# A change to a kernel

A Trainium2 kernel in raw Bass for eight cores. Each change is traced through the code before it is run; then its result is given, and at the end why.

## The inputs

From the reference program:

~~~python
kernel_name = 'mk_recurrent_d1_jaxref_1024_bf49bd'
def setup_inputs(seed: int = 0):
    np.random.seed(seed)
    _w = jnp.asarray
    def _L0_attn_setup():
        import jax, jax.numpy as jnp
        import numpy as np
        EPS = float(np.finfo(np.float32).eps)
        SEQ_LEN = 2048
        NUM_HEADS = 16
        DIM_EMB = 1024
        DIM_HEAD = DIM_EMB // NUM_HEADS
        DIM_K = DIM_EMB
        BATCH = 2
        def cosine_positional_encoding(seq_len, dim):
            idx = jnp.arange(seq_len, dtype=jnp.float32)
            scale = 1.0 / (10000.0 ** (jnp.arange(0, dim, 2, dtype=jnp.float32) / dim) + EPS)
            ang = idx[:, None] * scale[None, :]
            return jnp.stack([jnp.sin(ang), jnp.cos(ang)], axis=-1).reshape(seq_len, dim)
        key = jax.random.key(seed)
        ks = jax.random.split(key, 5)
        s = DIM_EMB ** (-0.5)
        return {'x': jax.random.normal(ks[0], (BATCH, SEQ_LEN, DIM_EMB), dtype=jnp.float32), 'Wq': jax.random.normal(ks[1], (DIM_EMB, DIM_EMB), dtype=jnp.float32) * s, 'Wk': jax.random.normal(ks[2], (DIM_EMB, DIM_EMB), dtype=jnp.float32) * s, 'Wv': jax.random.normal(ks[3], (DIM_EMB, DIM_EMB), dtype=jnp.float32) * s, 'Wo': jax.random.normal(ks[4], (DIM_EMB, DIM_EMB), dtype=jnp.float32) * s}
    _L0_attn_in = _L0_attn_setup()
    def _L0_ffn_setup():
        import jax, jax.numpy as jnp
        import numpy as np
        DIM = 1024
        HIDDEN = 3072
        SCALE = 1.0 / 127.0
        def _dequant(w_int, dtype):
            return w_int.astype(dtype) * jnp.asarray(SCALE, dtype)
        key = jax.random.key(seed)
        k_x, k_g, k_u, k_d = jax.random.split(key, 4)
        x = jax.random.normal(k_x, (4, 2048, DIM), dtype=jnp.float32)
        w_gate = jax.random.randint(k_g, (HIDDEN, DIM), -127, 128, dtype=jnp.int32)
        w_up = jax.random.randint(k_u, (HIDDEN, DIM), -127, 128, dtype=jnp.int32)
        w_down = jax.random.randint(k_d, (DIM, HIDDEN), -127, 128, dtype=jnp.int32)
        return {'x': x, 'w_gate': w_gate, 'w_up': w_up, 'w_down': w_down}
    _L0_ffn_in = _L0_ffn_setup()
    _d = {
        "L0_attn_x": _L0_attn_in["x"],
        "L0_attn_Wq": _L0_attn_in["Wq"],
        "L0_attn_Wk": _L0_attn_in["Wk"],
        "L0_attn_Wv": _L0_attn_in["Wv"],
        "L0_attn_Wo": _L0_attn_in["Wo"],
        "L0_ffn_w_gate": _L0_ffn_in["w_gate"],
        "L0_ffn_w_up": _L0_ffn_in["w_up"],
        "L0_ffn_w_down": _L0_ffn_in["w_down"],
    }
    _x0 = _d["L0_attn_x"]
    _d["L0_attn_x"] = jax.random.normal(jax.random.fold_in(jax.random.key(seed), 1), (4, 4096, 1024), dtype=_x0.dtype)
    del _x0
    return _d
~~~

## The kernel

This version passes the check below. Parts that the changes do not touch are left out, as marked.

~~~python
import math
import numpy as np
import ml_dtypes
from contextlib import ExitStack
import concourse.bass as bass
import concourse.mybir as mybir
from concourse.bass_utils import run_bass_kernel_spmd
F32 = mybir.dt.float32
BF16 = mybir.dt.bfloat16
I32 = mybir.dt.int32
AF = mybir.ActivationFunctionType
ALU = mybir.AluOpType
AX = mybir.AxisListType
NB, S, E, NP, HID = 4, 4096, 1024, 8, 3072
EC = E // 128
HC = HID // 128
OWN = S // 2
NT = S // 128
OT = OWN // 128
NJ = 4
SM = 1.0 / math.sqrt(E)
SCLAMP = 1280.0
CG = 0.25 / 127.0 ** 3
NCORES = 2 * NB
def core_rows(t):
    tiles = np.arange(NT)
    rows = (tiles[:, None] * 128 + np.arange(128)[None, :])
    return rows[t::2].reshape(-1), rows[1 - t::2].reshape(-1)
def pos_table():
    EPS = float(np.finfo(np.float32).eps)
    idx = np.arange(S, dtype=np.float64)
    scale = 1.0 / (10000.0 ** (np.arange(0, 64, 2, dtype=np.float64) / 64.0) + EPS)
    ang = idx[:, None] * scale[None, :]
    return np.stack([np.sin(ang), np.cos(ang)], axis=-1).reshape(S, 64).astype(np.float32)
# ... lines 35 to 37 left out
    def columns(w, n):
        return w.reshape(EC, 128, E // n, n).transpose(2, 1, 0, 3)
    lanes = np.arange(E).reshape(NP, 2, 2, 32).transpose(0, 2, 1, 3).reshape(-1)
    def hidden(w):
        return w.reshape(HC, 128, EC, 128).transpose(0, 3, 2, 1)
# ... lines 43 to 69 left out
def block_steps(j):
    full = [s for m in range(4 * j) for s in (m, OT + m)]
    own, oth = 4 * j, OT + 4 * j
    return [[(s, 0, 512, 0, None)] for s in full] + [
        [(own, 0, 512, 0, 0)],
        [(oth, 0, 512, 0, 1)],
        [(own + 1, 128, 384, 0, 0), (oth + 3, 384, 128, 384, 1)],
        [(oth + 1, 128, 384, 0, 1), (own + 3, 384, 128, 384, 0)],
        [(own + 2, 256, 256, 0, 0), (oth + 2, 256, 256, 256, 1)]]
STEP = [(p, j, i, pieces) for p in range(NP) for j in range(NJ)
        for i, pieces in enumerate(block_steps(j))]
LEN = [len(block_steps(j)) for j in range(NJ)]
PAIR = sum(LEN)
NSTEP = len(STEP)
NBATCH = NSTEP // 2
PB = PAIR // 2
def is_first(k):
    return STEP[k][2] == 0
def is_last(k):
    return STEP[k][2] == LEN[STEP[k][1]] - 1
def block_of(k):
    return NJ * STEP[k][0] + STEP[k][1]
def masks_of(k):
    return [x for x in STEP[k][3] if x[4] is not None]
MASKED_BY = np.cumsum([len(masks_of(k)) for k in range(NSTEP)]).tolist()
SUMS = [[] for _ in range(NBATCH + 2)]
SUMMED_IN = {}
SUM_GROUP, _groups = {}, 0
for _k in range(NSTEP):
    if is_first(_k):
        _ks = list(range(_k, _k + LEN[STEP[_k][1]]))
        for _i in range(0, len(_ks), 2):
# ... lines 102 to 104 left out
            _groups += 1
        SUMMED_IN[_group[-1] // 2 + 2] = block_of(_k)
def parts(unit):
    return 1 if unit[0] in ("n", "b") else EC
def time_of(unit):
    return 0.109 if unit[0] == "v" else 0.216
def pair_units(p):
    kq = [("k", p, g) for g in range(8)] + [("q", p, g) for g in range(NJ)]
    out = []
    for i, u in enumerate(kq):
        out.append(u)
        if i % 4 == 3:
            out.append(("n", p, i // 4))
    return out + [("b", p, 0)]
def base_time(b):
    return 1.16 + 0.216 * len(SUMS[b])
def spread_pair(p, v_units):
# ... lines 122 to 125 left out
    after, open_unit = batches[0], None
    for b in batches:
# ... lines 128 to 132 left out
        while queue or v_units or open_unit:
            if open_unit is None:
                head = queue[0] if queue else None
                small = head is not None and head[0] in ("n", "b")
                if small and (b >= after or last):
                    FILL[b].append((queue.pop(0), 0, 1))
                    todo -= 0.216
                    after = b + 1
                    room -= 0.216
                    if ended and not last:
                        break
                    continue
                behind = head is not None and not small and \
                    1.0 - len(queue) / n_kq <= 1.12 * (1.0 - len(v_units) / max(1, n_v)) + 0.04
                if head is not None and not small and (behind or not v_units):
                    open_unit = [queue.pop(0), 0]
                elif v_units:
                    open_unit = [v_units.pop(0), 0]
                else:
                    break
            u, lo = open_unit
            n = parts(u) - lo if last else min(parts(u) - lo, max(0, round(room / time_of(u))))
            if n == 0:
                break
# ... lines 157 to 160 left out
            if open_unit[1] == parts(u):
                if u[0] in ("k", "q"):
                    after = b + 1
                open_unit, ended = None, True
    assert not queue and not v_units and open_unit is None
def spread_out(units, batches, starts):
    units, open_unit = list(units), None
    todo = sum(parts(u) * time_of(u) for u in units)
    for b in batches:
# ... lines 170 to 172 left out
        while units or open_unit:
# ... lines 174 to 177 left out
            u, lo = open_unit
            n = parts(u) - lo if last else min(parts(u) - lo, max(0, round(room / time_of(u))))
            if n == 0:
                break
# ... lines 182 to 185 left out
            if open_unit[1] == parts(u):
                open_unit = None
    assert not units and open_unit is None
FIRST = []
_v = [("v", 0, c) for c in range(NT)]
# ... lines 191 to 197 left out
FIRST = [(_u, 0, parts(_u)) for _u in FIRST]
FILL = [[] for _ in range(NBATCH)]
for _p in range(NP - 1):
    spread_pair(_p, [("v", _p // 2 + 1, c) for c in range(16 * (_p % 2), 16 * (_p % 2) + 16)]
                if _p < 6 else [])
STRIPS = True
END_B = PB * (NP - 1)
spread_out([("o", q, e) for q in range(3) for e in range(EC)][:3 * EC - 3],
           range(END_B + 9, NBATCH), [END_B + 9, END_B + 15, END_B + 26])
LATE = [(("o", 2, _e), 0, EC) for _e in range(EC - 3, EC)]
END = [(("o", 3, _e), 0, EC) for _e in range(EC)]
UNIT = {}
# ... lines 210 to 212 left out
N_FIRST = len(FIRST)
BANK, BEFORE, _last = [], [], {}
for _n in range(len(UNIT)):
    _bank = _n % 4 if _n < N_FIRST else _n % 2
    BANK.append(_bank)
    BEFORE.append(_last.get(_bank))
    _last[_bank] = _n
def kq_ready(p):
    return 1 + max(UNIT[("k", p, 7)], UNIT[("q", p, NJ - 1)])
def v_ready(p):
    return 1 + UNIT[("v", p // 2, NT - 1)]
GU = ([(0, 0), (1, 0)] + [(0, 1), (1, 1), (2, 0), (2, 1)]
      + [(0, 2), (1, 2), (2, 2), (3, 0), (3, 1), (3, 2)] + [(h, 3) for h in range(4)]
      + [(h, q) for h in range(4, HC) for q in range(4)])
GU_AT = {hq: u for u, hq in enumerate(GU)}
LN_OWN = {0: 1, 2: 2, 6: 3}
LN_AT = {g: 18 + 16 * (g - 4) for g in range(4, 8)}
def stats_after(u):
    return [4 * g + u - a for g, a in LN_AT.items() if 0 <= u - a < 4]
def norm_after(u):
    return [4 * g + u - a - 5 for g, a in LN_AT.items() if 0 <= u - a - 5 < 4]
def turn_after(u):
    return [4 * g + u - a - 6 for g, a in LN_AT.items() if 0 <= u - a - 6 < 4]
def build_program():
    nc = bass.Bass("TRN2", target_bir_lowering=False)
    d = {}
    for name, shape, dt in (
            ("x_own", [OWN, E], F32), ("x_oth", [OWN, E], F32), ("x_t", [E, OWN], F32),
            ("pos", [128, S], F32), ("masks", [128, 256], BF16), ("ident", [128, 128], BF16),
            ("ones", [128, 128], BF16), ("sel", [128, 4], F32), ("wqk", [NP, 128, 2 * E], F32),
            ("wv", [NP // 2, 128, 2 * E], F32), ("wo", [E, E], F32),
            ("wgu", [HC, 128, 2 * E], I32), ("wd", [EC, 128, HID], I32)):
        d[name] = nc.dram_tensor(name, shape, dt, kind="ExternalInput").ap()
    d["out_t"] = nc.dram_tensor("out_t", [E, OWN], F32, kind="ExternalOutput").ap()
    gsp = nc.dram_tensor("g_spill", [E, OWN], F32, kind="Internal").ap()
# ... lines 248 to 250 left out
    BASE = 16512
    XN, H = 0, 65536
    TA, WR, XR, NB_, SMALL = 163840, 172032, 188416, 204800, 208896
    def at(name, offset, shape, dt=BF16):
        return nc.alloc_sbuf_tensor_at(name, [128] + shape, dt, offset=BASE + offset)
    def halves(t, n):
        return t[:].rearrange("p (a b) -> p a b", a=n)
    xn = [halves(at(f"xn{i}", XN + 32768 * i, [EC * OWN]), EC) for i in range(2)]
    h = halves(at("h", H, [HC * OWN]), HC)
    xo = [at(f"xo{n}", H + 32768 + 4096 * n, [E], F32) for n in range(OT)]
    tg = [at(f"tg{i}", TA + 2048 * i, [512], F32) for i in range(2)]
    ag = [at(f"ag{i}", TA + 4096 + 2048 * i, [512], F32) for i in range(2)]
    wgu = [at(f"wgu{i}", WR + 4096 * i, [2 * E]) for i in range(4)]
    wd = [at(f"wd{i}", WR + 6144 * i, [HID]) for i in range(2)]
    xr = [at(f"xr{i}", XR + 4096 * i, [E], F32) for i in range(4)]
    xb_own = [at(f"xbo{i}", H + 16384 + 2048 * i, [E]) for i in range(8)]
    xb_oth = [at(f"xb{i}", NB_ + 2048 * i, [E]) for i in range(2)]
    ao = halves(at("ao", H, [NP * OWN]), NP)
    kk = [at(f"kk{i}", H + 32768 + 8192 * i, [S]) for i in range(2)]
    qq = [at(f"qq{i}", H + 49152 + 4096 * i, [OWN]) for i in range(2)]
    ex = [at(f"ex{i}", H + 57344 + 2048 * i, [1024]) for i in range(8)]
    vv = [halves(at(f"vv{i}", a, [NT * 256]), NT) for i, a in enumerate((H + 73728, TA))]
    un = [at(f"un{i}", WR + 8192 + 2048 * i, [512], F32) for i in range(2)]
    wv = [at(f"wv{i}", a, [2 * E]) for i, a in enumerate((WR + 12288, H + 90112))]
    pos = at("pos", XR, [S])
    den = [at(f"den{i}", XR + 8192 + 2048 * i, [512], F32) for i in range(2)]
    rs = at("rs", XR + 12288, [512], F32)
    sq = [at(f"sq{i}", a, [512]) for i, a in enumerate(
        (XR + 14336, XR + 15360, SMALL + 1376, SMALL + 2400))]
    wqk = at("wqk_s", NB_, [2 * E])
    wo = halves(at("wo_s", XN, [EC * E]), EC)
    os_ = [at(f"os{i}", XN + 16384 + 2048 * i, [512], F32) for i in range(8)]
    gs = [at(f"gs{i}", XN + 32768 + 2048 * i, [512], F32) for i in range(8)]
    xs = [at(f"xs{i}", XN + 49152 + 2048 * i, [512], F32) for i in range(8)]
    ident = at("ident_s", SMALL, [128])
    ones = at("ones_s", SMALL + 256, [128])
    masks = at("masks_s", SMALL + 512, [256])
    bias = at("bias", SMALL + 1024, [NP * NJ], F32)
    powers = at("powers", SMALL + 1152, [4], F32)
    norm = at("norm", SMALL + 1184, [4], F32)
    kall = at("kall", SMALL + 1216, [1], F32)
    spread = at("spread", SMALL + 1248, [12])
    sel = at("sel_s", SMALL + 1280, [4], F32)
    st = [at(f"st{i}", SMALL + 1376 + 64 * i, [12], F32) for i in range(8)]
    mv = [at(f"mv{i}", SMALL + 1888 + 32 * i, [8], F32) for i in range(2)]
    var = [at(f"var{i}", SMALL + 1952 + 32 * i, [4], F32) for i in range(2)]
    rstd = [at(f"rstd{i}", SMALL + 2016 + 32 * i, [4], F32) for i in range(2)]
    def x_tile(n):
        return xo[n] if n < OT else xr[n % 4]
    def xb_tile(n):
        return xb_own[n % 8] if n < OT else xb_oth[n % 2]
    def xn_group(g):
        return xn[g // 4][:, :, (g % 4) * 512:(g % 4 + 1) * 512]
    def xn_tile(n):
        return xn[n // OT][:, :, (n % OT) * 128:(n % OT + 1) * 128]
    with ExitStack() as top:
        e = top.enter_context
        def sem(name):
            return e(nc.semaphore(name))
        def sems(name, n):
            return [sem(f"{name}{i}") for i in range(n)]
        sc = [e(nc.psum_tensor(f"sc{i}", [128, 1024], F32)) for i in range(2)]
        av = e(nc.psum_tensor("av", [128, 512], F32))
        sm = e(nc.psum_tensor("sm", [128, 512], F32))
        pf = [e(nc.psum_tensor(f"pf{i}", [128, 512], F32)) for i in range(2)]
        gate = [sc[0][:, 0:512], sc[1][:, 0:512], av[:]]
        up = [sc[0][:, 512:1024], sc[1][:, 512:1024], sm[:]]
        turned = [pf[i][:].bitcast(BF16) for i in range(2)]
        bank = [pf[0], pf[1], av, sm]
        ident_landed, consts_landed = sem("ident_landed"), sem("consts_landed")
        powers_set = sem("powers_set")
        x_landed, xr_landed = sems("x_landed", OT), sems("xr_landed", 4)
        bn_done, stats_done, var_done, rstd_done = (sem("bn_done"), sem("stats_done"),
                                                    sem("var_done"), sem("rstd_done"))
        xn_done, turn_done, turn_read = sem("xn_done"), sem("turn_done"), sem("turn_read")
        wgu_landed, wd_landed = sems("wgu_landed", 4), sems("wd_landed", 2)
        gate_done, up_done, tanh_done = sem("gate_done"), sem("up_done"), sem("tanh_done")
        silu_done, h_done = sem("silu_done"), sem("h_done")
        down_done, tanh2_done, g_done = sem("down_done"), sem("tanh2_done"), sem("g_done")
        g_spilled = sems("g_spilled", 2)
        pos_landed, wqk_landed, wv_landed = sem("pos_landed"), sem("wqk_landed"), sems("wv_landed", 2)
        wo_landed = sem("wo_landed")
        fill_full, fill_read, sq_done = sem("fill_full"), sem("fill_read"), sem("sq_done")
        spread_done, kall_done, bias_min = sem("spread_done"), sem("kall_done"), sem("bias_min")
        bias_ready = sem("bias_ready")
        sc_done, exp_done, masked, av_done = (sem("sc_done"), sem("exp_done"), sem("masked"),
                                              sem("av_done"))
        sm_done, sm_copied, sm_read = sem("sm_done"), sem("sm_copied"), sem("sm_read")
        av_read, ln_done, rs_done, ao_done = (sem("av_read"), sem("ln_done"), sem("rs_done"),
                                              sem("ao_done"))
        g_landed, xt_landed = sems("g_landed", 8), sems("xt_landed", 8)
        gated, out_ready, out_stored = sem("gated"), sem("out_ready"), sems("out_stored", 8)
        def down_of(v):
            return gate[v % 3]
        def out_unit(i):
            q, ec = i // EC, i % EC
            return slice(ec * 128, (ec + 1) * 128), slice(q * 512, (q + 1) * 512)
        with nc.Block("all") as block:
            @block.sync
            def _(sync):
                sync.dma_start(out=ident[:], in_=d["ident"]).then_inc(ident_landed, 16)
                for n in range(NT):
                    if n >= OT + 4:
                        sync.wait_ge(xn_done, n - 3)
                    landed = x_landed[n] if n < OT else xr_landed[n % 4]
                    sync.dma_start(out=x_tile(n)[:], in_=x_rows[n]).then_inc(landed, 16)
                for v in range(4 * EC):
                    rows, cols = slice(v // 4 * 128, v // 4 * 128 + 128), slice(v % 4 * 512, v % 4 * 512 + 512)
                    sync.wait_ge(g_done, v + 1)
                    sync.dma_start(out=gsp[rows, cols], in_=ag[v % 2][:]).then_inc(g_spilled[v % 2], 16)
                def load(i):
                    rows, cols = out_unit(i)
                    sync.dma_start(out=gs[i % 8][:], in_=gsp[rows, cols]).then_inc(g_landed[i % 8], 16)
                    sync.dma_start(out=xs[i % 8][:], in_=d["x_t"][rows, cols]).then_inc(xt_landed[i % 8], 16)
                for par in range(2):
                    sync.wait_ge(g_spilled[par], 16 * 2 * EC)
                sync.wait_ge(fill_full, kq_ready(NP - 1))
                for i in range(8):
                    load(i)
                for i in range(4 * EC):
                    rows, cols = out_unit(i)
                    sync.wait_ge(out_ready, i + 1)
                    sync.dma_start(out=d["out_t"][rows, cols], in_=os_[i % 8][:]
                                   ).then_inc(out_stored[i % 8], 16)
                    if i + 8 < 4 * EC:
                        load(i + 8)
                for i in range(8):
                    sync.wait_ge(out_stored[i], 16 * EC // 2)
            @block.gpsimd
            def _(gpsimd):
                def hidden_done(hc):
                    gpsimd.wait_ge(up_done, 1 + max(GU_AT[hc, q] for q in range(4)))
                def scale_of(g, tile=None):
                    cols = slice(0, 4) if tile is None else slice(tile, tile + 1)
                    gpsimd.wait_ge(var_done, g + 4 if tile is None else tile + 1)
                    gpsimd.tensor_tensor(rstd[g % 2][:, cols], var[g % 2][:, cols], powers[:, cols], ALU.pow
                                         ).then_inc(rstd_done, 1)
                gpsimd.dma_start(out=wgu[0][:], in_=d["wgu"][0]).then_inc(wgu_landed[0], 16)
                gpsimd.memset(powers[:], -0.5).then_inc(powers_set, 1)
                gpsimd.wait_ge(powers_set, 1)
                for n in range(4):
                    scale_of(0, n)
                for hc in range(1, HC):
                    if hc >= 4:
                        hidden_done(hc - 4)
                    else:
                        gpsimd.wait_ge(x_landed[4 * hc - 1], 16)
                    gpsimd.dma_start(out=wgu[hc % 4][:], in_=d["wgu"][hc]).then_inc(wgu_landed[hc % 4], 16)
                    if hc < 4:
                        scale_of(hc)
                    if hc in (8, 12, 16, 20):
                        scale_of(hc // 4 + 2)
                    if hc == 21:
                        gpsimd.wait_ge(xn_done, NT)
                        gpsimd.dma_start(out=pos[:], in_=d["pos"]).then_inc(pos_landed, 16)
                        gpsimd.wait_ge(turn_done, NT)
                        gpsimd.dma_start(out=wqk[:], in_=d["wqk"][0]).then_inc(wqk_landed, 16)
                for ec in range(EC):
                    if ec < 2:
                        hidden_done(HC - 3 + ec)
                    else:
                        gpsimd.wait_ge(down_done, 4 * (ec - 1))
                    gpsimd.dma_start(out=wd[ec % 2][:], in_=d["wd"][ec]).then_inc(wd_landed[ec % 2], 16)
                    if ec == 1:
                        hidden_done(HC - 1)
                        gpsimd.dma_start(out=wv[0][:], in_=d["wv"][0]).then_inc(wv_landed[0], 16)
                gpsimd.wait_ge(down_done, 4 * EC)
                gpsimd.dma_start(out=wv[1][:], in_=d["wv"][1]).then_inc(wv_landed[1], 16)
                for p in range(1, NP):
                    gpsimd.wait_ge(fill_full, kq_ready(p - 1))
                    gpsimd.dma_start(out=wqk[:], in_=d["wqk"][p]).then_inc(wqk_landed, 16)
                    if p in (1, 3):
                        duo = (p + 3) // 2
                        gpsimd.wait_ge(fill_full, 1 + UNIT["v", duo - 2, NT - 1])
                        gpsimd.dma_start(out=wv[duo % 2][:], in_=d["wv"][duo]).then_inc(wv_landed[duo % 2], 16)
                gpsimd.wait_ge(fill_full, kq_ready(NP - 1))
                gpsimd.dma_start(out=wo, in_=wo_rows).then_inc(wo_landed, 16)
            @block.tensor
            def _(tensor):
                def turn(n):
                    if n == 0:
                        tensor.wait_ge(ident_landed, 16)
                    tensor.wait_ge(xn_done, n + 1)
                    if n >= 2:
                        tensor.wait_ge(turn_read, n - 1)
                    for ec in range(EC):
                        mm = tensor.matmul(turned[n % 2][:, ec * 128:(ec + 1) * 128],
                                           xb_tile(n)[:, ec * 128:(ec + 1) * 128], ident[:],
                                           start=True, stop=True, is_transpose=True)
                    mm.then_inc(turn_done, 1)
                def gate_up(u):
                    hc, q = GU[u]
                    tensor.wait_ge(wgu_landed[hc % 4], 16 * (hc // 4 + 1))
                    tensor.wait_ge(turn_read, 4 * (q + 1))
                    if u >= 3:
                        tensor.wait_ge(h_done, u - 2)
                    for dst, first, done in ((gate[u % 3], 0, gate_done), (up[u % 3], E, up_done)):
                        for ec in range(EC):
                            mm = tensor.matmul(dst, wgu[hc % 4][:, first + ec * 128:first + (ec + 1) * 128],
                                               xn_group(q)[:, ec, :], start=(ec == 0), stop=(ec == EC - 1))
                        mm.then_inc(done, 1)
# ... lines 452 to 461 left out
                for v in range(4 * EC):
                    ec, q = v // 4, v % 4
                    tensor.wait_ge(wd_landed[ec % 2], 16 * (ec // 2 + 1))
                    if v < 3:
                        tensor.wait_ge(h_done, max(GU_AT[HC - 1, q] + 1, len(GU) - 2 + v))
                    else:
                        tensor.wait_ge(h_done, len(GU))
                        tensor.wait_ge(g_done, v - 2)
# ... lines 470 to 474 left out
                def fill(unit, lo, hi, strips):
                    n = UNIT[unit]
                    dst = bank[BANK[n]]
                    lanes = [slice(32 * t, 32 * t + 32) for t in range(4)] if strips else [slice(0, 128)]
                    if lo == 0 and BEFORE[n] is not None:
                        tensor.wait_ge(fill_read, BEFORE[n] + 1)
                    if lo == 0 and n == 2:
                        tensor.wait_ge(g_done, 4 * EC)
                    if unit[0] in ("k", "q"):
                        _, p, g = unit
                        if lo == 0:
                            if n == 0:
                                tensor.wait_ge(turn_read, NT)
                            tensor.wait_ge(wqk_landed, 16 * (p + 1))
                        first = 0 if unit[0] == "k" else E
                        for ec in range(lo, hi):
                            for lane in lanes:
# ... lines 492 to 510 left out
                    elif unit[0] == "b":
                        tensor.wait_ge(spread_done, unit[1] + 1)
                        for lane in lanes:
                            mm = tensor.matmul(dst[lane, 0:12], ones[:, lane], spread[:], start=True, stop=True)
                    else:
                        _, q, ec = unit
                        if lo == 0:
                            tensor.wait_ge(wo_landed, 16)
                            tensor.wait_ge(ao_done, NJ * (NP - 1) + q + 1)
                        for rc in range(lo, hi):
                            for lane in lanes:
                                at0 = ec * 128
                                mm = tensor.matmul(dst[lane, :], wo[:, rc, at0 + lane.start:at0 + lane.stop],
                                                   ao[:, rc, q * 512:(q + 1) * 512],
                                                   start=(rc == 0), stop=(rc == NP - 1))
                    if hi == parts(unit):
                        mm.then_inc(fill_full, 1)
                def scores(k):
                    p, j, i, pieces = STEP[k]
                    if i == 0 and j == 0:
                        tensor.wait_ge(fill_read, kq_ready(p))
                    if k >= 2:
# ... lines 533 to 541 left out
                def values(k):
# ... lines 543 to 551 left out
                    for piece in pieces:
                        slot, q0, w, c0, _ = piece
                        for t in range(4):
                            mm = tensor.matmul(av[32 * t:32 * t + 32, q0:q0 + w],
                                               vv[p // 2 % 2][:, slot, p % 2 * 128 + 32 * t:p % 2 * 128 + 32 * t + 32],
                                               ex[k % 8][:, t % 2 * 512 + c0:t % 2 * 512 + c0 + w],
                                               start=is_first(k), stop=is_last(k) and piece is pieces[-1])
                    mm.then_inc(av_done, 1)
                def sums(ks):
                    if is_first(ks[0]) and block_of(ks[0]) >= 1:
                        tensor.wait_ge(sm_read, block_of(ks[0]))
                    n = max(len(STEP[k][3]) for k in ks)
                    for idx in range(-n, 0):
                        for i, k in enumerate(ks):
# ... lines 566 to 569 left out
                            for hd in range(2):
                                t = 2 * i + hd
                                mm = tensor.matmul(sm[32 * t:32 * t + 32, q0:q0 + w], ones[:, 0:32],
                                                   ex[k % 8][:, hd * 512 + c0:hd * 512 + c0 + w],
                                                   start=is_first(ks[0]),
                                                   stop=idx == -1 and (is_last(k) or is_last(k + 1)))
                    mm.then_inc(sm_done, 1)
                for unit, lo, hi in FIRST:
                    fill(unit, lo, hi, False)
                for b in range(NBATCH):
                    scores(2 * b)
                    scores(2 * b + 1)
                    early = b >= 1 and is_last(2 * b - 2)
                    if early:
                        values(2 * b - 2)
# ... lines 585 to 599 left out
            def _(scalar):
                def turned_out(n):
                    scalar.wait_ge(turn_done, n + 1)
                    scalar.copy(xn_tile(n), turned[n % 2].rearrange("p (ec t) -> p ec t", ec=EC)
                                ).then_inc(turn_read, 1)
                scalar.wait_ge(x_landed[3], 16)
                scalar.dma_start(out=ones[:], in_=d["ones"]).then_inc(consts_landed, 16)
                scalar.dma_start(out=masks[:], in_=d["masks"]).then_inc(consts_landed, 16)
                scalar.dma_start(out=sel[:], in_=d["sel"]).then_inc(consts_landed, 16)
                for n in range(4):
                    turned_out(n)
                for u in range(len(GU)):
                    if u in (2, 6, 12):
                        g = {2: 1, 6: 2, 12: 3}[u]
                        for n in range(4 * g, 4 * g + 4):
                            turned_out(n)
                    scalar.wait_ge(gate_done, u + 1)
                    if u >= 2:
                        scalar.wait_ge(silu_done, u - 1)
                    scalar.activation(tg[u % 2][:], gate[u % 3], AF.Tanh, scale=1.0 / 254.0
                                      ).then_inc(tanh_done, 1)
                    for n in turn_after(u):
                        turned_out(n)
                for v in range(4 * EC):
                    scalar.wait_ge(down_done, v + 1)
                    if v < 2:
                        scalar.wait_ge(silu_done, len(GU))
                    else:
                        scalar.wait_ge(g_done, v - 1)
                    scalar.activation(tg[v % 2][:], down_of(v), AF.Tanh, scale=CG).then_inc(tanh2_done, 1)
                def log_sum(blk):
                    scalar.wait_ge(sm_read, blk + 1)
                    scalar.activation(den[blk % 2][0:64, :], den[blk % 2][0:64, :], AF.Ln).then_inc(ln_done, 1)
                def reciprocal(blk, half):
                    scalar.wait_ge(ln_done, blk + 1)
                    if half == 0 and blk >= 1:
                        scalar.wait_ge(ao_done, blk)
                    scalar.activation(rs[64 * half:64 * half + 64, :], den[blk % 2][0:64, :], AF.Exp,
                                      scale=-1.0).then_inc(rs_done, 1)
                for k in range(NSTEP):
                    p, j, i, _ = STEP[k]
                    if i == 0 and j == 0:
                        scalar.wait_ge(bias_ready, p + 1)
                    scalar.wait_ge(sc_done, k + 1)
                    if k >= 8:
                        scalar.wait_ge(sm_done, SUM_GROUP[k - 8] + 1)
                    scalar.activation(ex[k % 8][:], sc[k % 2][:], AF.Exp, scale=SM,
                                      bias=bias[:, NJ * p + j:NJ * p + j + 1]).then_inc(exp_done, 1)
                    if k % 2 == 1:
                        b = k // 2
                        if b - 1 in SUMMED_IN:
                            log_sum(SUMMED_IN[b - 1])
                        if b - 2 in SUMMED_IN:
                            reciprocal(SUMMED_IN[b - 2], 0)
                        if b - 3 in SUMMED_IN:
                            reciprocal(SUMMED_IN[b - 3], 1)
                log_sum(NP * NJ - 1)
                reciprocal(NP * NJ - 1, 0)
                reciprocal(NP * NJ - 1, 1)
            @block.vector
            def _(vector):
                def stats(n):
                    s, x = st[n % 8], x_tile(n)
                    if n < OT:
                        vector.wait_ge(x_landed[n], 16)
                    else:
                        vector.wait_ge(xr_landed[n % 4], 16 * (n // 4 - OT // 4 + 1))
                    vector.bn_stats(s[:, 0:6], x[:, 0:512])
                    vector.bn_stats(s[:, 6:12], x[:, 512:1024]).then_inc(bn_done, 1)
                    vector.wait_ge(bn_done, n + 1)
                    if n % 4 == 0 and n >= 8:
                        vector.wait_ge(xn_done, n - 4)
                    g, i = n // 4 % 2, n % 4
                    vector.bn_aggr(mv[g][:, 2 * i:2 * i + 2], s[:]).then_inc(stats_done, 1)
                    if n < 4:
                        vector.wait_ge(stats_done, n + 1)
                        vector.tensor_scalar(var[g][:, i:i + 1], mv[g][:, 2 * i + 1:2 * i + 2], 1e-5, None,
                                             ALU.add).then_inc(var_done, 1)
                    elif i == 3:
                        vector.wait_ge(stats_done, n + 1)
                        vector.tensor_scalar(var[g][:], mv[g][:].rearrange("p (i two) -> p i two", two=2)[:, :, 1],
                                             1e-5, None, ALU.add).then_inc(var_done, 1)
                def normalise(n):
                    g, i = n // 4, n % 4
                    vector.wait_ge(rstd_done, n + 1 if g == 0 else g + 4)
                    if 8 <= n < OT:
                        vector.wait_ge(turn_done, n - 7)
                    if n >= OT + 2:
                        vector.wait_ge(turn_done, n - 1)
                    vector.tensor_scalar(xb_tile(n)[:], x_tile(n)[:], mv[g % 2][:, 2 * i:2 * i + 1],
                                         rstd[g % 2][:, i:i + 1], ALU.subtract, ALU.mult
                                         ).then_inc(xn_done, 1)
                def own_group(g):
                    for n in range(4 * g, 4 * g + 4):
                        stats(n)
                    for n in range(4 * g, 4 * g + 4):
                        normalise(n)
# ... lines 697 to 701 left out
                for u in range(len(GU)):
# ... lines 703 to 706 left out
                    vector.scalar_tensor_tensor(ag[u % 2][:], tg[u % 2][:], 1.0, gate[u % 3],
                                                ALU.add, ALU.mult).then_inc(silu_done, 1)
                    vector.wait_ge(up_done, u + 1)
                    vector.wait_ge(silu_done, u + 1)
                    vector.tensor_tensor(h[:, hc, q * 512:(q + 1) * 512], ag[u % 2][:], up[u % 3],
                                         ALU.mult).then_inc(h_done, 1)
                    for n in stats_after(u):
                        stats(n)
                    for n in norm_after(u):
                        normalise(n)
                for v in range(4 * EC):
                    vector.wait_ge(tanh2_done, v + 1)
                    if v >= 2:
                        vector.wait_ge(g_spilled[v % 2], 16 * (v // 2))
                    else:
                        vector.wait_ge(h_done, len(GU))
                    vector.scalar_tensor_tensor(ag[v % 2][:], tg[v % 2][:], 1.0, down_of(v),
                                                ALU.add, ALU.mult).then_inc(g_done, 1)
                def fill(unit):
                    n = UNIT[unit]
                    src = bank[BANK[n]]
                    if unit[0] in ("k", "q"):
                        kind, p, g = unit
                        dst = (kk if kind == "k" else qq)[p % 2][:, g * 512:(g + 1) * 512]
                        if n == 0:
                            vector.wait_ge(pos_landed, 16)
                        if p >= 2 and g == 0:
                            vector.wait_ge(sc_done, PAIR * (p - 1))
                        vector.wait_ge(fill_full, n + 1)
                        vector.tensor_tensor(dst, src[:], pos[:, g * 512:(g + 1) * 512], ALU.add
                                             ).then_inc(fill_read, 1)
                        vector.wait_ge(fill_read, n + 1)
                        if g % 4 == 0 and (kind, p, g) != ("k", 0, 0):
                            before = {"q": ("n", p, 1), "k": ("n", p, 0) if g else ("n", p - 1, 2)}[kind]
                            vector.wait_ge(fill_full, UNIT[before] + 1)
                        vector.tensor_tensor(sq[g % 4][:], dst, dst, ALU.mult).then_inc(sq_done, 1)
                    elif unit[0] == "v":
                        _, duo, c = unit
                        if c == 0 and duo >= 2:
                            vector.wait_ge(av_done, PAIR * 2 * (duo - 1))
                        if c == 0 and duo == 1:
                            for par in range(2):
                                vector.wait_ge(g_spilled[par], 16 * 2 * EC)
                        vector.wait_ge(fill_full, n + 1)
                        vector.tensor_copy(vv[duo % 2][:, c, :], src[:, 0:256]).then_inc(fill_read, 1)
                    elif unit[0] == "n":
# ... lines 753 to 755 left out
                        if i == 2:
                            vector.wait_ge(fill_read, n + 1)
                            for c in range(3):
                                op = vector.tensor_scalar(spread[:, 4 * c:4 * c + 4], sel[:], norm[:, c:c + 1],
                                                          None, ALU.mult)
                            op.then_inc(spread_done, 1)
                    elif unit[0] == "b":
                        p = unit[1]
                        vector.wait_ge(fill_full, n + 1)
                        vector.reduce_max(kall[:], src[:, 0:8], axis=AX.X).then_inc(kall_done, 1)
                        b = bias[:, NJ * p:NJ * (p + 1)]
                        vector.wait_ge(kall_done, p + 1)
                        vector.tensor_scalar(b, src[:, 8:12], kall[:, 0:1], 0.5, ALU.add, ALU.mult
                                             ).then_inc(fill_read, 1)
                        vector.wait_ge(fill_read, n + 1)
                        vector.tensor_scalar(b, b, SCLAMP, -SM, ALU.min, ALU.mult).then_inc(bias_min, 1)
                        vector.wait_ge(bias_min, p + 1)
                        vector.tensor_scalar(b, b, 12.0, None, ALU.add).then_inc(bias_ready, 1)
                    else:
                        _, q, ec = unit
                        i = EC * q + ec
# ... lines 777 to 780 left out
                        vector.scalar_tensor_tensor(os_[i % 8][:], src[:], CG, gs[i % 8][:],
                                                    ALU.mult, ALU.mult).then_inc(fill_read, 1)
                        vector.wait_ge(xt_landed[i % 8], 16 * (i // 8 + 1))
                        vector.wait_ge(fill_read, n + 1)
                        vector.tensor_tensor(os_[i % 8][:], os_[i % 8][:], xs[i % 8][:], ALU.add
                                             ).then_inc(out_ready, 1)
                def mask(k):
                    for _, _, _, c0, m in masks_of(k):
                        part = ex[k % 8][:].rearrange("p (hd c) -> p hd c", hd=2)[:, :, c0:c0 + 128]
                        vector.wait_ge(exp_done, k + 1)
                        vector.tensor_tensor(part, part,
                                             masks[:, m * 128:(m + 1) * 128].unsqueeze(1).broadcast_to([128, 2, 128]),
                                             ALU.mult).then_inc(masked, 1)
                def values_out(k):
                    blk = block_of(k)
                    vector.wait_ge(av_done, k + 1)
                    if blk >= 2:
                        vector.wait_ge(ao_done, blk - 1)
                    vector.tensor_copy(un[blk % 2][:], av[:]).then_inc(av_read, 1)
                def sums_out(k):
                    blk = block_of(k)
                    d = den[blk % 2][0:64, :]
                    vector.wait_ge(sm_done, SUM_GROUP[k] + 1)
                    if blk >= 2:
                        vector.wait_ge(rs_done, 2 * (blk - 1))
                    vector.tensor_copy(d, sm[64:128, :]).then_inc(sm_copied, 1)
                    vector.wait_ge(sm_copied, blk + 1)
                    vector.tensor_tensor(d, sm[0:64, :], d, ALU.add).then_inc(sm_read, 1)
                def block_scaled(blk):
                    p, j = blk // NJ, blk % NJ
                    vector.wait_ge(rs_done, 2 * (blk + 1))
                    vector.wait_ge(av_read, blk + 1)
                    vector.tensor_tensor(ao[:, p, j * 512:(j + 1) * 512], un[blk % 2][:], rs[:], ALU.mult
                                         ).then_inc(ao_done, 1)
                vector.wait_ge(consts_landed, 48)
                for unit, lo, hi in FIRST:
                    fill(unit)
                for b in range(NBATCH):
                    for k in (2 * b - 2, 2 * b - 1):
                        if k >= 0:
                            mask(k)
                    if b >= 1 and is_last(2 * b - 2):
                        values_out(2 * b - 2)
                    for unit, lo, hi in FILL[b]:
                        if hi == parts(unit):
                            fill(unit)
                    if b >= 1 and is_last(2 * b - 1):
                        values_out(2 * b - 1)
                    if b - 4 in SUMMED_IN:
                        block_scaled(SUMMED_IN[b - 4])
                    for ks in SUMS[b]:
                        if is_last(ks[-1]):
# ... lines 833 to 836 left out
                sums_out(NSTEP - 1)
                block_scaled(NP * NJ - 1)
                for unit, lo, hi in LATE + END:
                    fill(unit)
# ... lines 841 to 857 left out
~~~

## The check

Each version is built for the chip and then run in the instruction-level simulator with its race detector on. The run must end, and the outputs must be finite and agree with the reference within bounds. A version can fail by a data race, a semaphore race, a deadlock, NaN or inf, wrong values, a read of memory that it has not written, or a refusal by the build. The simulator fills memory that was never written with NaN and refuses most reads of bytes that still belong to an earlier tile.

## Change 1, to the kernel above

~~~diff
--- before.py
+++ after.py
@@ -274,7 +274,6 @@
     wv = [at(f"wv{i}", a, [2 * E]) for i, a in enumerate((WR + 12288, H + 90112))]
     pos = at("pos", XR, [S])
     den = [at(f"den{i}", XR + 8192 + 2048 * i, [512], F32) for i in range(2)]
-    rs = at("rs", XR + 12288, [512], F32)
     sq = [at(f"sq{i}", a, [512]) for i, a in enumerate(
         (XR + 14336, XR + 15360, SMALL + 1376, SMALL + 2400))]
     wqk = at("wqk_s", NB_, [2 * E])
@@ -287,6 +286,7 @@
     masks = at("masks_s", SMALL + 512, [256])
     bias = at("bias", SMALL + 1024, [NP * NJ], F32)
     powers = at("powers", SMALL + 1152, [4], F32)
+    minus = at("minus", SMALL + 3424, [1], F32)
     norm = at("norm", SMALL + 1184, [4], F32)
     kall = at("kall", SMALL + 1216, [1], F32)
     spread = at("spread", SMALL + 1248, [12])
@@ -336,6 +336,7 @@
         sc_done, exp_done, masked, av_done = (sem("sc_done"), sem("exp_done"), sem("masked"),
                                               sem("av_done"))
         sm_done, sm_copied, sm_read = sem("sm_done"), sem("sm_copied"), sem("sm_read")
+        inv_done = sem("inv_done")
         av_read, ln_done, rs_done, ao_done = (sem("av_read"), sem("ln_done"), sem("rs_done"),
                                               sem("ao_done"))
         g_landed, xt_landed = sems("g_landed", 8), sems("xt_landed", 8)
@@ -387,7 +388,8 @@
                                          ).then_inc(rstd_done, 1)
                 gpsimd.dma_start(out=wgu[0][:], in_=d["wgu"][0]).then_inc(wgu_landed[0], 16)
                 gpsimd.memset(powers[:], -0.5).then_inc(powers_set, 1)
-                gpsimd.wait_ge(powers_set, 1)
+                gpsimd.memset(minus[:], -1.0).then_inc(powers_set, 1)
+                gpsimd.wait_ge(powers_set, 2)
                 for n in range(4):
                     scale_of(0, n)
                 for hc in range(1, HC):
@@ -416,6 +418,11 @@
                         gpsimd.dma_start(out=wv[0][:], in_=d["wv"][0]).then_inc(wv_landed[0], 16)
                 gpsimd.wait_ge(down_done, 4 * EC)
                 gpsimd.dma_start(out=wv[1][:], in_=d["wv"][1]).then_inc(wv_landed[1], 16)
+                def reciprocal(blk):
+                    d = den[blk % 2]
+                    gpsimd.wait_ge(sm_read, blk + 1)
+                    gpsimd.tensor_tensor(d[:], d[:], minus[:, 0:1].broadcast_to([128, 512]), ALU.pow
+                                         ).then_inc(rs_done, 1)
                 for p in range(1, NP):
                     gpsimd.wait_ge(fill_full, kq_ready(p - 1))
                     gpsimd.dma_start(out=wqk[:], in_=d["wqk"][p]).then_inc(wqk_landed, 16)
@@ -423,8 +430,13 @@
                         duo = (p + 3) // 2
                         gpsimd.wait_ge(fill_full, 1 + UNIT["v", duo - 2, NT - 1])
                         gpsimd.dma_start(out=wv[duo % 2][:], in_=d["wv"][duo]).then_inc(wv_landed[duo % 2], 16)
+                    if p >= 2:
+                        reciprocal(NJ * (p - 2) + 3)
+                    for j in range(3):
+                        reciprocal(NJ * (p - 1) + j)
                 gpsimd.wait_ge(fill_full, kq_ready(NP - 1))
                 gpsimd.dma_start(out=wo, in_=wo_rows).then_inc(wo_landed, 16)
+                reciprocal(NJ * (NP - 2) + 3)
             @block.tensor
             def _(tensor):
                 def turn(n):
@@ -628,14 +640,13 @@
                         scalar.wait_ge(g_done, v - 1)
                     scalar.activation(tg[v % 2][:], down_of(v), AF.Tanh, scale=CG).then_inc(tanh2_done, 1)
                 def log_sum(blk):
+                    d = den[blk % 2]
                     scalar.wait_ge(sm_read, blk + 1)
-                    scalar.activation(den[blk % 2][0:64, :], den[blk % 2][0:64, :], AF.Ln).then_inc(ln_done, 1)
-                def reciprocal(blk, half):
-                    scalar.wait_ge(ln_done, blk + 1)
-                    if half == 0 and blk >= 1:
-                        scalar.wait_ge(ao_done, blk)
-                    scalar.activation(rs[64 * half:64 * half + 64, :], den[blk % 2][0:64, :], AF.Exp,
-                                      scale=-1.0).then_inc(rs_done, 1)
+                    scalar.activation(d[:], d[:], AF.Ln).then_inc(ln_done, 1)
+                def reciprocal(blk):
+                    d = den[blk % 2]
+                    scalar.wait_ge(ln_done, blk - NJ * (NP - 1) + 1)
+                    scalar.activation(d[:], d[:], AF.Exp, scale=-1.0).then_inc(inv_done, 1)
                 for k in range(NSTEP):
                     p, j, i, _ = STEP[k]
                     if i == 0 and j == 0:
@@ -647,15 +658,12 @@
                                       bias=bias[:, NJ * p + j:NJ * p + j + 1]).then_inc(exp_done, 1)
                     if k % 2 == 1:
                         b = k // 2
-                        if b - 1 in SUMMED_IN:
+                        if SUMMED_IN.get(b - 1, -1) >= NJ * (NP - 1):
                             log_sum(SUMMED_IN[b - 1])
-                        if b - 2 in SUMMED_IN:
-                            reciprocal(SUMMED_IN[b - 2], 0)
-                        if b - 3 in SUMMED_IN:
-                            reciprocal(SUMMED_IN[b - 3], 1)
+                        if SUMMED_IN.get(b - 2, -1) >= NJ * (NP - 1):
+                            reciprocal(SUMMED_IN[b - 2])
                 log_sum(NP * NJ - 1)
-                reciprocal(NP * NJ - 1, 0)
-                reciprocal(NP * NJ - 1, 1)
+                reciprocal(NP * NJ - 1)
             @block.vector
             def _(vector):
                 def stats(n):
@@ -799,18 +807,22 @@
                     vector.tensor_copy(un[blk % 2][:], av[:]).then_inc(av_read, 1)
                 def sums_out(k):
                     blk = block_of(k)
-                    d = den[blk % 2][0:64, :]
+                    d = den[blk % 2]
                     vector.wait_ge(sm_done, SUM_GROUP[k] + 1)
                     if blk >= 2:
-                        vector.wait_ge(rs_done, 2 * (blk - 1))
-                    vector.tensor_copy(d, sm[64:128, :]).then_inc(sm_copied, 1)
-                    vector.wait_ge(sm_copied, blk + 1)
-                    vector.tensor_tensor(d, sm[0:64, :], d, ALU.add).then_inc(sm_read, 1)
+                        vector.wait_ge(ao_done, blk - 1)
+                    vector.tensor_copy(d[0:64, :], sm[64:128, :]).then_inc(sm_copied, 1)
+                    vector.tensor_copy(d[64:128, :], sm[0:64, :]).then_inc(sm_copied, 1)
+                    vector.wait_ge(sm_copied, 2 * (blk + 1))
+                    vector.tensor_tensor(d[:], sm[:], d[:], ALU.add).then_inc(sm_read, 1)
                 def block_scaled(blk):
                     p, j = blk // NJ, blk % NJ
-                    vector.wait_ge(rs_done, 2 * (blk + 1))
+                    if p < NP - 1:
+                        vector.wait_ge(rs_done, blk + 1)
+                    else:
+                        vector.wait_ge(inv_done, blk - NJ * (NP - 1) + 1)
                     vector.wait_ge(av_read, blk + 1)
-                    vector.tensor_tensor(ao[:, p, j * 512:(j + 1) * 512], un[blk % 2][:], rs[:], ALU.mult
+                    vector.tensor_tensor(ao[:, p, j * 512:(j + 1) * 512], un[blk % 2][:], den[blk % 2][:], ALU.mult
                                          ).then_inc(ao_done, 1)
                 vector.wait_ge(consts_landed, 48)
                 for unit, lo, hi in FIRST:
~~~

### Trace

**Step 1. The hunks in order.**
- `rs` (XR+12288) goes away.
- `minus`, `[128,1]` F32, appears at SMALL+3424.
- Semaphore `inv_done` is added.
- GpSimd gets a second memset that increments `powers_set`, and its wait rises to 2.
- GpSimd gets `reciprocal(blk)`: `pow` in place on `den[blk % 2]`, counted by `rs_done`.
- Calls to it are woven into the `p` loop and follow the `wo` load.
- ScalarE's `log_sum` and `reciprocal` act on all 128 partitions of `den`, for blocks 28 to 31 only, counted by `ln_done` and `inv_done`.
- VectorE's `sums_out` fills both halves of `den`; `sm_copied` rises twice per block, and the guard changes from `rs_done` to `ao_done`.
- `block_scaled` waits on `rs_done` or `inv_done` and reads `den`.

**Step 2. Space for `minus`.** The last neighbour is `sq[3]` at SMALL+2400, 512 BF16 = 1024 bytes, ending at SMALL+3424 exactly. In bytes: 16512 + 208896 + 3424 = 228832, plus 4 = 228836. The partition has 224 KiB = 229376 active bytes. It fits with 540 bytes left, and 228832 is a multiple of 4. No printed tensor starts at or beyond that offset.

**Step 3. Who writes `minus` before its first read?** `gpsimd.memset(minus[:], -1.0).then_inc(powers_set, 1)`, then `wait_ge(powers_set, 2)`. Both increments come from one engine and only the full count of 2 is awaited, so both memsets have completed. Every reciprocal follows that wait on the same queue.

**Step 4. Is the Pool instruction legal?** `tensor_tensor` with `ALU.pow` on GpSimd already exists in `scale_of`. The new one has F32 SBUF operands at partition 0, with a free-dimension broadcast of one column to 512, the shape idea `mask` also uses. No PSUM operand is present, which is the rule the Trainium skill's PSUM page sets for GpSimd. The value is x to the power -1 and the sums are sums of exponentials, so the result has the meaning of the old exp(-ln x). Locals named `d` inside the nested functions shadow the dict only there; `d["wqk"]` stays in the outer function.

**Step 5. Do both halves of `den` hold the right sums?** In `sums`, t = 2*i + hd, so `sm` rows 0–63 hold heads 0 and 1 for i = 0, and rows 64–127 the same heads for i = 1. Copy 1 puts rows 64–127 in `d[0:64]`; copy 2 puts rows 0–63 in `d[64:128]`. Adding `sm[:]` gives upper+lower in each half. The old `rs` held the same inverse twice. `av` rows 32*t use head t % 2, so the arrangement matches. The add has one PSUM and one SBUF input, within the one-PSUM-input limit.

**Step 6. Is the read of the copies ordered?** Block 0: `sm_copied` reaches 2, wait 2. Block 5: wait 12. Block 31: wait 64. Two increments per block from one engine and the add behind each pair; no later copy can supply a missing count, since the next copies come after the wait. `sm_read` still rises once, after the add, and `sums` awaits it before reusing `sm`.

**Step 7. Removed waits.** The old `ao_done >= blk` in ScalarE's `reciprocal` guarded `rs`, which no longer exists. The old `rs_done` wait in `sums_out` guarded reads of `den`. Now the last reader of `den` is `block_scaled(blk-2)`, and `wait_ge(ao_done, blk - 1)` covers blocks 0 to blk-2. Block 2 needs 1, block 31 needs 30. Does that wait sit after `block_scaled(blk-2)` on VectorE's own queue, or can it block itself? LEN is 5, 13, 21, 29. `SUMMED_IN` puts a block in batch T = last step // 2 + 2 and scaling at T+4. The closest blocks two apart are j=3 and the next pair's j=1, 18 steps or 9 batches apart, so scaling comes first. The call of `sums_out` inside the loop is partly left out (833 to 836), but its place under `SUMS[b]` is printed.

**Step 8. Pool order and counts.** p=1 gives blocks 0, 1, 2; p=2 gives 3, 4, 5, 6; p=7 gives 23, 24, 25, 26; the tail gives 27. That is 28 increments in block order, so `rs_done >= blk + 1` means exactly blocks 0 to blk. `rs_done` has no other printed producer.

**Step 9. Can Pool's in-order queue deadlock?** Iteration p first waits `kq_ready(p-1)`.
- p=1: pair 0's k and q precede its scores. The v wait is on duo 0, which `spread_pair` never receives (its duos start at 1), so those units are in FIRST. `wqk[1]` is issued before reciprocals 0 to 2.
- p=2: `wqk[2]` now follows reciprocal 2. Block 2 ends at step 38, T = 21, while pair 0 ends at batch 34. The load serves fills during pair 1, and reciprocal 2 needs only `sm_read` 3 from pair 0.
- p=3: the extra wait is for ("v", 1, 31), placed by `spread_pair(1)`. Reciprocal 7 stands behind it. Block 7 is scaled at 135 // 2 + 6 = batch 73, in pair 2, whose values use duo 1, so that unit lies earlier. Duo 3 serves pairs 6 and 7.
- p=7: `wqk[7]`, then 23 to 26.
- Tail: `kq_ready(7)` is met before pair 7's scores, then the `wo` load is issued, then reciprocal 27. Block 27 is scaled in pair 7.

In every case the wait ahead of a reciprocal is met by work of an earlier place than VectorE's wait for it. The bodies of `spread_pair` and `values` are partly left out; the scores' `wait_ge(fill_read, kq_ready(p))` carries the k/q part. No cycle appears.

**Step 10. ScalarE's share.** `.get(b - 1, -1) >= 28` selects blocks 28, 29, 30; block 31 has T = 543 // 2 + 2 = 273, beyond the loop, and is handled after it. `ln_done` counts 1 to 4, awaited as blk - 27. `inv_done` likewise: block 28 waits 1, block 31 waits 4. Block 30 ends at step 514, T = 259, scaled at 263, below 272. Inversion is issued at T+2, ahead of scaling at T+4. In place Ln then Exp is ordered by `ln_done`.

**Step 11. First use of the upper `den` rows.** `den` overlies `xr[2]` and `xr[3]`. Those are read by VectorE's own `normalise`. Before FIRST finishes, GpSimd's `pos` load waits `xn_done` at 32, `pos_landed` is awaited by the first fill, and `sums_out` comes later, so the old readers are finished. The same bytes on rows 64–127 follow that order. Later, Pool's `pow` is between `sm_read` and `rs_done`, ScalarE never touches blocks below 28, and each `block_scaled` waits on its producer.

**Step 12. Weighing.** No fault followed to an end. The riskiest new access is Pool's in-place `pow` on `den`, fenced by `sm_read`, then `rs_done`, then `ao_done` (`vector.wait_ge(ao_done, blk - 1)`). The residual doubt is the queue placement against unseen fill scheduling. The forecast is that the version will pass.

Verdict before the run: it passes the check (chance of passing: 88 in 100).

### Result

The version passed the check. It also gave the right result on a Trainium2 chip.

## Why change 1 passed

A near version failed with a semaphore race:

~~~text
SemaphoreRace: DVE (I-22239) waits for semaphore $167 rs_done >= 28, which can be met by Pool (I-585) (incremented it to 28) and also by Activation (I-19585) (incremented it to 29): on hardware the wait may pass after either.
~~~

From that version to this one:

~~~diff
--- before.py
+++ after.py
@@ -337,4 +337,5 @@
                                               sem("av_done"))
         sm_done, sm_copied, sm_read = sem("sm_done"), sem("sm_copied"), sem("sm_read")
+        inv_done = sem("inv_done")
         av_read, ln_done, rs_done, ao_done = (sem("av_read"), sem("ln_done"), sem("rs_done"),
                                               sem("ao_done"))
@@ -646,5 +647,5 @@
                     d = den[blk % 2]
                     scalar.wait_ge(ln_done, blk - NJ * (NP - 1) + 1)
-                    scalar.activation(d[:], d[:], AF.Exp, scale=-1.0).then_inc(rs_done, 1)
+                    scalar.activation(d[:], d[:], AF.Exp, scale=-1.0).then_inc(inv_done, 1)
                 for k in range(NSTEP):
                     p, j, i, _ = STEP[k]
@@ -817,5 +818,8 @@
                 def block_scaled(blk):
                     p, j = blk // NJ, blk % NJ
-                    vector.wait_ge(rs_done, blk + 1)
+                    if p < NP - 1:
+                        vector.wait_ge(rs_done, blk + 1)
+                    else:
+                        vector.wait_ge(inv_done, blk - NJ * (NP - 1) + 1)
                     vector.wait_ge(av_read, blk + 1)
                     vector.tensor_tensor(ao[:, p, j * 512:(j + 1) * 512], un[blk % 2][:], den[blk % 2][:], ALU.mult
~~~

The place most likely to break is the handover between blocks 27 and 28, where the inverting engine changes from Pool to ScalarE. Block 27 ends at step 475 and is scaled in batch 243. Block 28 ends at step 480, so its sums leave in batch 242, earlier. `vector.wait_ge(ao_done, blk - 1)` asks only 27 there, that is blocks 0 to 26. ScalarE can therefore take block 28's logarithm and exponential while Pool's `pow` for block 27 is still pending.

In the near version both engines incremented `rs_done`. The message shows it: the wait `rs_done >= 28` could be met by Pool's increment or by Activation's. In the printed code VectorE waits on `rs_done` only in `block_scaled`, for `blk + 1`, so the wait for 28 is that of `block_scaled(27)`, which could then read `den[1]` before its inversion.

The passing version sends ScalarE's count to `inv_done` and selects by `if p < NP - 1:`. `rs_done` then has one producer, Pool, with 28 increments in block order (3 + 6·4 + 1); `inv_done` has ScalarE's four. The rule, from the message: a wait must not be one that can be met by an increment it does not count, where that increment is ordered neither after the wait nor after the increments it counts.

`den` itself is reused safely, since `sums_out` waits for the scaling two blocks back.

The trace in hindsight. The forecast was right. Step 8 decided it: 28 ordered increments and no other producer of `rs_done`; step 10 did the same for `inv_done`.

Step 11 is false in "`den` overlies xr[2] and xr[3]": both buffers span XR+8192 to XR+12288, which is `xr[2]` alone; the removed `rs` lay in `xr[3]`. Step 9 is false in "pair 0 ends at batch 34": its last step, 67, is in batch 33.

Step 5 rested partly on the left-out lines of `sums`, step 9 on those of `spread_pair` and `values`. The run settles the doubt about Pool's queue placement: no deadlock occurred.

To carry over. When a change splits one per-block job between two engines, check for each count a consumer awaits whether an increment of the other engine that the wait does not count is ordered neither after the wait nor after the increments that the wait counts. If so, give each engine its own semaphore.
